# Extra indirect, strided and single-row DMA transfers at the tail of the fast path, on the Pool and SP queues

A Trainium2 kernel in raw Bass, reviewed for correctness before it was run.

## The reference

~~~python
import numpy as np
import jax
import jax.numpy as jnp
def _softmax(x, axis=-1):
    return jax.nn.softmax(x, axis=axis)
def _gelu(x):
    return jax.nn.gelu(x, approximate=True)
def _silu(x):
    return jax.nn.silu(x)
def _sigmoid(x):
    return jax.nn.sigmoid(x)
def _layernorm(x, axis=-1, eps=1e-05):
    m = jnp.mean(x, axis=axis, keepdims=True)
    v = jnp.var(x, axis=axis, keepdims=True)
    return (x - m) / jnp.sqrt(v + eps)
def _scatter_add(tgt, idx, src, axis=0):
    return tgt.at[idx].add(src)
def _segment_sum(src, seg, n):
    return jax.ops.segment_sum(src, seg, n)
kernel_name = 'mk_gnn_resnorm_d1_gnn_r8_3a8f78'
def setup_inputs(seed: int=0):
    np.random.seed(seed)
    _w = jnp.asarray
    def _rec_inputs():
        import jax
        import jax.numpy as jnp
        _gk = jax.random.key(seed)
        x = -8.776e-05 + 1 * jax.random.normal(jax.random.fold_in(_gk, 1), (6250, 256), jnp.float32)
        _s = jax.random.randint(jax.random.fold_in(_gk, 2), (100000,), 0, 6250, jnp.int32)
        _d = jax.random.randint(jax.random.fold_in(_gk, 3), (100000,), 0, 6250, jnp.int32)
        _loop = jnp.arange(6250, dtype=jnp.int32)
        src = jnp.concatenate([_s, _d, _loop])
        dst = jnp.concatenate([_d, _s, _loop])
        _o = jnp.argsort(dst, stable=True)
        src = src[_o]
        dst = dst[_o]
        edge_type_16 = jax.random.randint(jax.random.fold_in(_gk, 12), (206250,), 0, 16, jnp.int32)
        edge_weight1 = jax.random.uniform(jax.random.fold_in(_gk, 13), (206250, 1), jnp.float32, 0.0, 0.999998)
        return (x, src, dst, edge_type_16, edge_weight1)
    x, src, dst, edge_type_16, edge_weight1 = _rec_inputs()
    def _L0_gnn_setup():
        import jax, jax.numpy as jnp
        import numpy as np
        N_NODES = 2500
        N_EDGES = 40000
        NUM_RELS = 16
        IN_FEAT = 256
        OUT_FEAT = 256
        key = jax.random.key(seed)
        k_h, k_w, k_n, k_s, k_d, k_r = jax.random.split(key, 6)
        h = jax.random.normal(k_h, (N_NODES, IN_FEAT), dtype=jnp.float32)
        weight = jax.random.normal(k_w, (NUM_RELS, IN_FEAT, OUT_FEAT), dtype=jnp.float32)
        norm = jax.random.uniform(k_n, (N_EDGES, 1), dtype=jnp.float32)
        src = jax.random.randint(k_s, (N_EDGES,), 0, N_NODES, dtype=jnp.int32)
        dst = jax.random.randint(k_d, (N_EDGES,), 0, N_NODES, dtype=jnp.int32)
        rel_type = jax.random.randint(k_r, (N_EDGES,), 0, NUM_RELS, dtype=jnp.int32)
        return {'h': h, 'weight': weight, 'norm': norm, 'src': src, 'dst': dst, 'rel_type': rel_type}
    _L0_gnn_all = _L0_gnn_setup()
    _L0_gnn_in = {k: v for k, v in _L0_gnn_all.items() if k in ('weight',)}
    del _L0_gnn_all
    return {'x': x, 'src': src, 'dst': dst, 'edge_type_16': edge_type_16, 'edge_weight1': edge_weight1, 'L0_gnn_weight': _L0_gnn_in['weight']}
def reference(x, src, dst, edge_type_16, edge_weight1, L0_gnn_weight):
    import jax
    import jax.numpy as jnp
    def _L0_gnn_ref(h, weight, norm, src, dst, rel_type):
        import jax, jax.numpy as jnp
        import numpy as np
        N_NODES = 2500
        N_EDGES = 40000
        NUM_RELS = 16
        IN_FEAT = 256
        OUT_FEAT = 256
        transformed = jnp.einsum('ni,rio->rno', h, weight)
        msg = transformed[rel_type, src] * norm
        out = jax.ops.segment_sum(msg, dst, num_segments=h.shape[0])
        return out
    x = _layernorm(x + _L0_gnn_ref(x, L0_gnn_weight, edge_weight1, src, dst, edge_type_16), axis=-1)
    return x
_drawn_inputs = setup_inputs
def setup_inputs(seed=0):
    import zlib
    import numpy as np
    out = dict(_drawn_inputs(seed))
    spreads = {}
    factors = {}
    for name, (base, spread) in spreads.items():
        noise = np.random.default_rng([zlib.crc32(name.encode()), seed]).standard_normal(out[name].shape)
        drawn = base * np.exp(spread * noise) if base else spread * noise
        out[name] = jnp.asarray(drawn.astype(out[name].dtype))
    for name, factor in factors.items():
        out[name] = (out[name] * factor).astype(out[name].dtype)
    return out
~~~

## The kernel before

This version passed the check below.

Parts that the change does not touch are left out, as marked.

~~~python
from collections import namedtuple
from contextlib import ExitStack
from itertools import count
from math import ceil, sqrt
import concourse.bass as bass
from concourse import mybir
ALU = mybir.AluOpType
ACT = mybir.ActivationFunctionType
AX_X = mybir.AxisListType.X
F32 = mybir.dt.float32
F32R = mybir.dt.float32r
I32 = mybir.dt.int32
P = 128
EPS = 1e-5
SB = 128
UNIT = 1
SPREAD = 3.9
def windows(nodes, edges):
    degree = edges / nodes
    sigma = sqrt(degree)
    tiles = ceil((degree * SB + SPREAD * sigma * sqrt(SB)) / P)
    spans = []
# ... lines 23 to 42 left out
def build(nc, x, src, dst, rel, norm, weight, out):
    N, F = x.shape
    E = src.shape[0]
    R = weight.shape[0]
    KH = F // P
    NB = ceil(N / SB)
    LAST = N - (NB - 1) * SB
    WIN = windows(N, E)
    CT = len(WIN)
    CE = CT * P
    GN = 512 // R
    GROUPS = SB // GN
    OPEN = 2
    RING = 11
    WIDE_FROM, WIDE = 2, 17
    PARTS = ceil(N / GN)
    PT = 10
    BT = GROUPS * PT
    PART_EDGES = PT * P
    SHARED = 6
    DEGREE = E / N
    WMAX = max(end - first for first, end in WIN) * R
    SROW = 330
    SROWS = E // SROW
    SP = 125
    SC = SROWS // SP
    PACK = 125
    BOUNDS = PARTS - GROUPS
    HALF = BOUNDS // 2
    FIRST_AT, TOTAL_AT = 16, 212
    PAD_DST = 1 << 19
    assert CT <= BT and GROUPS % OPEN == 0 and PARTS == GROUPS * NB
    assert SROWS * SROW == E and SP * SC == SROWS and 2 * HALF == BOUNDS <= 192 and E % PACK == 0
    plan = [[Step(t, t, first, end, [(g, max(first, g * GN), min(end, (g + 1) * GN)) for g in range(GROUPS)
                                     if first < (g + 1) * GN and end > g * GN])
             for t, (first, end) in enumerate(WIN)]]
    for b in range(1, NB):
        steps = []
        for s in range(GROUPS):
            part, base = GROUPS * b + s, GN * s
            if part > GROUPS:
                steps.append(Step(PT * s, BT + s, base - SHARED, base, [(part - 1, base - SHARED, base)]))
            for j, (first, end) in enumerate(part_windows(DEGREE, min(GN, N - GN * part), PT)):
                steps.append(Step(PT * s + j, PT * s + j, base + first, base + end,
                                  [(part, base + first, base + end)]))
        plan.append(steps)
    LAST_TILES = len([1 for step in plan[NB - 1] if step.row >= BT - PT and step.column < BT])
    length = [len(steps) for steps in plan] + [BT, BT]
    start_of = [sum(length[:b]) for b in range(NB + 3)]
    flat = [(b, step) for b in range(NB) for step in plan[b]]
    opens, closes, row_done = {}, {}, {}
    for n, (b, step) in enumerate(flat):
        row_done[b, step.row] = n
        for part, _, _ in step.parts:
            opens.setdefault(part, n)
            closes[part] = n
    ends = list(range(len(flat)))
    ends_before = [sum(1 for end in ends if end < n) for n in range(len(flat))]
    slot_of, last_user, user = [], [], {}
    for n in range(len(flat)):
        later = n - start_of[WIDE_FROM]
        slot_of.append(n % RING if later < 0 else
                       (start_of[WIDE_FROM] + later % WIDE) % RING if later % WIDE < RING else later % WIDE)
        last_user.append(user.get(slot_of[n], -1))
        user[slot_of[n]] = n
    EVAC_LAG = 4
    LOWER_LAG = 9
    SLOTS = 3
    CONVERT, TURN, COPY, KEYS = range(4)
    FIRST_PREPARE = (14, 15, 16, 17)
    SECOND_PREPARE = (1, 2, 4, 6)
    PREPARE = (18, 21, 26, 31)
    AHEAD = 2
    SEEK_ROW, SEEK_GATHER, SEEK_EDGE, SEEK_TURN, SEEK_TABLE, SEEK_COUNTS, SEEK_COPY = 2, 8, 10, 9, 11, 12, 13
    WEIGHTS_AT = {12 + n * 23 // R: n for n in range(R)}
    WEIGHTS_BEFORE = 2
    SURE = 8
    CONFIRM = 3
    PRODUCT_FROM = 8
    NORM_AT = 10
    ENDED_AT, TOTAL_STEP, FLAG_AT = 12, 14, 18
    def products_at(b, t):
        if b == NB - 1:
            return 2 if PRODUCT_FROM <= t < PRODUCT_FROM + KH * R // 2 else 0
        def upto(t):
            return 0 if t < PRODUCT_FROM else ceil(KH * R * (t - PRODUCT_FROM + 1) / (length[b] - PRODUCT_FROM))
        return upto(t) - upto(t - 1)
    DIRECT = 4
    ET = 125
    NT = E // ET
    NR = 125
    NN = N // NR
    assert NT * ET == E and NN * NR == N and KH * P == F and ET <= P
    acc = nc.dram_tensor("acc", [N, F], F32, kind="Internal").ap()
    packed = nc.dram_tensor("packed", [4, E + PART_EDGES], I32, kind="Internal").ap()
    norm_i = norm.rearrange("e a -> (e a)").bitcast(I32)
    with ExitStack() as ctx:
        def sb(name, shape, dt=F32):
            return ctx.enter_context(nc.sbuf_tensor(name, shape, dt))
        fast = ExitStack()
        def sbf(name, shape, dt=F32):
            return fast.enter_context(nc.sbuf_tensor(name, shape, dt))
        def sem(name):
            return ctx.enter_context(nc.semaphore(name))
# ... lines 147 to 164 left out
        pad_i = sb("pad_i", [64, 2, PART_EDGES // 64], I32)
        raw = sb("raw", [BT, 4, P], I32)
        raw_f = sb("raw_f", [BT, 3, P])
        meta = sb("meta", [P, SLOTS, 4, BT])
        idx = sb("idx", [P, SLOTS, BT], I32)
        key_a = sb("key_a", [P, BT])
        key_all = sb("key_all", [P, BT])
        key = sb("key", [P, SLOTS, BT + GROUPS])
        key_in = sb("key_in", [P, BT + GROUPS])
        key_hit = sb("key_hit", [P, BT + GROUPS])
        tile_no = sb("tile_no", [P, PT])
        hits = sb("hits", [P, 1])
        total = sb("total", [P, 1])
        first_base = sb("first_base", [P, CT])
        first_width = sb("first_width", [P, CT])
        win_base = sb("win_base", [P, BT + GROUPS])
        win_width = sb("win_width", [P, BT + GROUPS])
        block_base = sb("block_base", [P, NB + 1])
        col_iota = sb("col_iota", [P, WMAX])
        rows = sb("rows", [P, BT, F])
        spread = sb("spread", [P, RING, WMAX])
        xr = sb("xr", [P, F])
        direct_idx = sb("direct_idx", [P, DIRECT], I32)
        z_rows = sb("z_rows", [P, 3, F])
        z, z_own, z_out = (z_rows[:, n, :] for n in range(3))
# ... lines 190 to 213 left out
        g_y = sb("g_y", [P, F])
        g_eq = sb("g_eq", [P, P])
        g_dup = sb("g_dup", [P, P])
        g_ndup = sb("g_ndup", [P, 1])
        g_to = sb("g_to", [P, 1])
        g_toi = sb("g_toi", [P, 1], I32)
        n_stat = sb("n_stat", [P, 6])
        n_mv = sb("n_mv", [P, 2])
        n_std = sb("n_std", [P, 1])
        n_rstd = sb("n_rstd", [P, 1])
        n_out = sb("n_out", [P, F])
        ps_a = ctx.enter_context(nc.psum_tensor("ps_a", [P, OPEN, KH, GN * R], F32))
        ps_m = ctx.enter_context(nc.psum_tensor("ps_m", [P, 512], F32))
        ps_i = ctx.enter_context(nc.psum_tensor("ps_i", [P, 512], F32))
        ps_z = ctx.enter_context(nc.psum_tensor("ps_z", [P, 2, 512], F32))
        spare = rows[:, CT:BT, :].rearrange("p t f -> p (t f)")
        hit_dst = spare[:, 0:2 * SROW].bitcast(I32).rearrange("p (q e) -> p q e", q=2)
        bound_row, first_tile, first_near = (spare[:, n:n + BOUNDS]
                                             for n in range(2 * SROW, 2 * SROW + 3 * BOUNDS, BOUNDS))
        over_below = below.rearrange("p c b -> p (c b)")
        over_w_raw = w_raw.rearrange("p a k n -> p (a k n)")
        fit = SC * BOUNDS // WMAX
        assert WIDE - RING <= fit + 2 * KH * F // WMAX
        def spread_at(n):
            later = slot_of[n] - RING
            if later < 0:
                return spread[:, slot_of[n], :]
            if later < fit:
                return over_below[:, later * WMAX:later * WMAX + WMAX]
            return over_w_raw[:, (later - fit) * WMAX:(later - fit) * WMAX + WMAX]
        hit_cmp = z_rows.rearrange("p n f -> p (n f)")[:, 0:2 * SROW].rearrange("p (q e) -> p q e", q=2)
        ps_f = ps_m[:, 256:512]
        iota = ps_i[:, 0:WMAX]
        ps_t = ps_m[:, 0:KH * P].rearrange("p (k e) -> p k e", k=KH)
        ps_d = ps_z[:, 1, 0:P]
        ps_r = ps_a[:, :, 0, :]
        ps_s = ps_z[:, 0, 0:F]
        general_weights_in = sem("general_weights_in")
        constants_made = sem("constants_made")
        acc_filled = sem("acc_filled")
        general_started = sem("general_started")
        tile_edges_in = sem("tile_edges_in")
        src_rows_in = sem("src_rows_in")
        dst_rows_in = sem("dst_rows_in")
        messages_turned = sem("messages_turned")
        messages_copied = sem("messages_copied")
        relation_multiplied = sem("relation_multiplied")
        relation_added = sem("relation_added")
        sums_made = sem("sums_made")
        rows_updated = sem("rows_updated")
        rows_stored = sem("rows_stored")
        general_steps = sem("general_steps")
        norm_rows_in = sem("norm_rows_in")
        norm_deviation_made = sem("norm_deviation_made")
        norm_variance_made = sem("norm_variance_made")
        norm_rows_made = sem("norm_rows_made")
        norm_rows_stored = sem("norm_rows_stored")
        tile_ended = sem("tile_ended")
        ticks = sem("ticks")
        samples_in = sem("samples_in")
        edges_packed = sem("edges_packed")
# ... lines 275 to 289 left out
        edges_turned = sem("edges_turned")
        edges_copied = sem("edges_copied")
        keys_made = sem("keys_made")
        spreads_made = sem("spreads_made")
        tiles_summed = sem("tiles_summed")
        a_upper_made = sem("a_upper_made")
        products_made = sem("products_made")
        own_rows_in = sem("own_rows_in")
        residual_added = sem("residual_added")
        upper_added = sem("upper_added")
        variance_steps = sem("variance_steps")
        deviation_made = sem("deviation_made")
        rows_normalised = sem("rows_normalised")
        rows_out = sem("rows_out")
        seek_steps = sem("seek_steps")
        flag_steps = sem("flag_steps")
        blocks_counted = sem("blocks_counted")
        count_ended = sem("count_ended")
        rstd_made = sem("rstd_made")
        key_steps = sem("key_steps")
        window_bases_made = sem("window_bases_made")
        window_widths_made = sem("window_widths_made")
        columns_made = sem("columns_made")
        optional_rows_in = sem("optional_rows_in")
        w_upper_made = sem("w_upper_made")
        w_lower_made = sem("w_lower_made")
        a_lower_made = sem("a_lower_made")
        rows_in = [sem(f"rows_in{n}") for n in range(GROUPS * SURE // 2)]
        late_in = [sem(f"late_in{s}") for s in range(GROUPS)]
        weights_in = [sem(f"weights_in{n}") for n in range(2)]
        block = ctx.enter_context(nc.Block())
        G = slice(0, ET)
        def wait(eng, s, b, per, more):
            if b * per + more > 0:
                eng.wait_ge(s, b * per + more)
        def blocks(eng, one):
            for k in range(NB + 2):
                one(k, k < NB, 1 <= k <= NB, 2 <= k)
        def signals(n):
            return ends_before[n] + 1 if n >= 0 else 0
        def prepared(b, t, step):
            if b == 0:
                return [1] if t == FIRST_PREPARE[step] else []
            found = [2] if b == 1 and t == SECOND_PREPARE[step] else []
            if t == PREPARE[step] and 3 <= b + AHEAD < NB:
                found.append(b + AHEAD)
            return found
        evacuated_at = {}
        for part, n in closes.items():
            evacuated_at.setdefault(n, []).append(part)
        def columns(b):
            return CT if b == 0 else BT
        def own_tiles(b):
            return [step.row for step in plan[b] if step.column < BT]
        def pair(row):
            return row // PT * (SURE // 2) + row % PT // 2
        def is_late(b, row):
            return row % PT >= SURE or (b == 0 and row == CT - 1)
        upto, so_far = {}, {}
        for b in range(NB):
            for row in own_tiles(b):
                if not is_late(b, row):
# ... lines 352 to 354 left out
        def arrives(b, row):
            return late_in[row // PT] if is_late(b, row) else rows_in[pair(row)]
        def arrival(b, row):
            if is_late(b, row):
                return late_in[row // PT], 16 if row == CT - 1 else 32
            return rows_in[pair(row)], upto[b, row]
        def fast_sync(sp):
            def load_edges(b):
                for s in range(GROUPS):
                    n = GROUPS * (b - 1) + s
                    first = sp.value_load(first_i[0:1, n:n + 1], min_val=0, max_val=E)
                    sp.dma_start(raw[PT * s:PT * s + PT, :, :],
                                 packed[:, bass.ds(first, PART_EDGES)].rearrange("a (j p) -> j a p", p=P)).then_inc(
                                     edges_in, 16)
            def raw_left(b):
                sp.wait_ge(edges_converted, b)
                sp.wait_ge(edges_turned, b)
            def load_weights(n):
                if n >= 2:
                    sp.wait_ge(w_lower_made, n - 1)
                sp.dma_start(w_raw[:, n % 2, :, :], weight[n, :, :].rearrange("(k p) n -> p k n", p=P)).then_inc(
                    weights_in[n % 2], 16)
            sp.dma_start(direct_idx[:, :], src[0:DIRECT * P].rearrange("(j p) -> p j", p=P),
                         allow_slow_non_contiguous=True).then_inc(direct_idx_in, 16)
            for a, v in enumerate((src, dst, rel, norm_i)):
                sp.dma_start(raw[0:CT, a, :], v[0:CE].rearrange("(j p) -> j p", p=P)).then_inc(edges_in, 16)
            sp.dma_start(sample_i[0:SP, :], dst.rearrange("(p c e) -> p c e", c=SC, e=SROW)[:, :, 0],
                         allow_slow_non_contiguous=True).then_inc(samples_in, 16)
            sp.dma_start(xr[:, :], x[0:SB, :]).then_inc(own_rows_in, 16)
            for n in range(WEIGHTS_BEFORE):
                load_weights(n)
            sp.wait_ge(first_edges_ready, 1)
            sp.wait_ge(edges_packed, 8 * 16)
            raw_left(1)
            load_edges(1)
            for n in range(WEIGHTS_BEFORE, R):
                load_weights(n)
            raw_left(2)
            load_edges(2)
            raw_left(3)
            load_edges(3)
            for b in range(1, NB):
                if b + 3 < NB:
                    raw_left(b + 3)
                    load_edges(b + 3)
                sp.wait_ge(rows_normalised, b)
                rows_of = min(SB, N - b * SB)
                sp.dma_start(out[(b - 1) * SB:b * SB, :], z_out[:, :]).then_inc(rows_out, 16)
                sp.dma_start(xr[0:rows_of, :], x[b * SB:b * SB + rows_of, :]).then_inc(own_rows_in, 16)
            sp.wait_ge(rows_normalised, NB)
            EVEN = LAST // 16 * 16
            sp.dma_start(out[(NB - 1) * SB:N - LAST + EVEN, :], z_out[0:EVEN, :]).then_inc(rows_out, 16)
            sp.dma_start(out[N - LAST + EVEN:N, :], z_out[EVEN:LAST, :]).then_inc(rows_out, 16)
            flag = uncounted(sp)
            sp.wait_ge(rows_out, (NB + 1) * 16)
            return flag
        def fast_pool(pool):
            pool.memset(ident[:, :], 0.0).then_inc(constants_made, 1)
            pool.iota(bound_row[:, :], [[GN, BOUNDS]], base=SB, channel_multiplier=0,
                      allow_small_or_imprecise_dtypes=True).then_inc(constants_made, 1)
            pool.iota(bound_col[:, :], [[GN * HALF, 2]], base=SB, channel_multiplier=GN,
                      allow_small_or_imprecise_dtypes=True).then_inc(constants_made, 1)
            pool.wait_ge(constants_made, 3)
            pool.affine_select(out=ident[:, :], in_=ident[:, :], compare_op=ALU.not_equal, fill=1.0,
                               base=0, pattern=[[-1, P]], channel_multiplier=1).then_inc(constants_made, 1)
            pool.iota(tile_no[:, :], [[1, PT]], base=0, channel_multiplier=0,
                      allow_small_or_imprecise_dtypes=True).then_inc(constants_made, 1)
            pool.memset(pad_i[:, 0, :], 0).then_inc(padding_made, 1)
            pool.memset(pad_i[:, 1, :], PAD_DST).then_inc(padding_made, 1)
            pool.iota(block_base[:, :], [[SB * R, NB + 1]], base=0, channel_multiplier=0,
                      allow_small_or_imprecise_dtypes=True).then_inc(constants_made, 1)
            pool.iota(col_iota[:, :], [[1, WMAX]], base=1, channel_multiplier=0,
                      allow_small_or_imprecise_dtypes=True).then_inc(constants_made, 1)
            for width, t0, t1 in runs([(step.end - step.first) * R for step in plan[0]]):
                pool.memset(first_width[:, t0:t1], float(width)).then_inc(window_widths_made, 1)
            gathered = [pool.alloc_register(f"gathered{s}") for s in range(GROUPS)]
            def gather(b, row, arrived):
                index = direct_idx[:, row:row + 1] if b == 0 and row < DIRECT else idx[:, b % SLOTS, row:row + 1]
                pool.indirect_dma_start(rows[:, row, :], None, x,
                                        bass.IndirectOffsetOnAxis(ap=index, axis=0)).then_inc(arrived, 16)
            def confirm(s):
                pool.wait_ge(late_in[s], gathered[s])
                pool.sem_inc(optional_rows_in, 1)
            def buffer_left(b, row):
                used = [row_done[b - 1, r] for r in ([row, row + 1] if row % PT == SURE else [row]) if (b - 1, r) in row_done]
                if used:
                    pool.wait_ge(tiles_summed, signals(max(used)))
            def gather_first():
                pool.wait_ge(direct_idx_in, 16)
                for t in range(CT):
                    if t == DIRECT:
                        pool.wait_ge(keys_made, 1)
                    if t == SEEK_GATHER:
                        pool.wait_ge(hit_row_made, 1)
                        for q in range(2):
                            pool.indirect_dma_start(hit_dst[0:HALF, q, :], None, dst.rearrange("(r e) -> r e", e=SROW),
                                                    bass.IndirectOffsetOnAxis(ap=hit_row_i[0:HALF, q:q + 1], axis=0),
                                                    bounds_check=SROWS - 1, oob_is_err=False).then_inc(hit_row_in, 16)
                    gather(0, t, arrives(0, t))
                for s in range(GROUPS):
                    pool.reg_mov(gathered[s], 32 if PT * s + PT <= CT else 16)
            def gather_block(b):
                pool.wait_ge(keys_made, b + 1)
                for row in own_tiles(b):
                    s, j = row // PT, row % PT
                    n = GROUPS * (b - 1) + s
                    if j <= SURE:
                        buffer_left(b, row)
                    if j == CONFIRM and n > 0:
                        confirm((s - 1) % GROUPS)
                    if j < SURE:
                        gather(b, row, arrives(b, row))
                    elif j == SURE:
                        tiles = pool.value_load(tiles_i[0:1, n:n + 1], min_val=-BOUNDS * P, max_val=BOUNDS * P)
                        with pool.If(tiles > SURE):
                            gather(b, row, late_in[s])
                            pool.reg_add(gathered[s], gathered[s], 16)
                            with pool.If(tiles > SURE + 1):
                                gather(b, row + 1, late_in[s])
                                pool.reg_add(gathered[s], gathered[s], 16)
            gather_first()
            pool.wait_ge(tile_counts_ready, 1)
            for b in range(1, NB):
                gather_block(b)
        def fast_vector(dve):
            seek_step = count(1)
            key_step = count(1)
            def done(ins):
                ins.then_inc(seek_steps, 1)
                dve.wait_ge(seek_steps, next(seek_step))
            def seek_samples():
                dve.wait_ge(samples_in, 16)
                done(dve.tensor_copy(sample[0:SP, :], sample_i[0:SP, :]))
                for c in range(SC):
                    dve.tensor_scalar(below[0:SP, c, :], bound_row[0:SP, :], sample[0:SP, c:c + 1], None,
                                      ALU.is_gt).then_inc(samples_compared, 1)
            B = slice(0, HALF)
            def seek_row():
                dve.wait_ge(samples_counted, 1)
                done(dve.tensor_scalar(hit_row[B, :], ps_f[B, 0:2], -1.0, 0.0, ALU.add, ALU.max))
                dve.tensor_copy(hit_row_i[B, :], hit_row[B, :]).then_inc(hit_row_made, 1)
            def seek_edge():
                dve.wait_ge(hit_row_in, 32)
                for q in range(2):
                    done(dve.tensor_scalar(hit_cmp[B, q, :], hit_dst[B, q, :], bound_col[B, q:q + 1], None, ALU.is_lt))
                    done(dve.reduce_sum(hit_cnt[B, q:q + 1], hit_cmp[B, q, :], axis=AX_X))
                dve.scalar_tensor_tensor(out=first_edge[B, :], in0=hit_row[B, :], scalar=float(SROW),
                                         in1=hit_cnt[B, :], op0=ALU.mult, op1=ALU.add).then_inc(first_edge_made, 1)
            def seek_table():
                dve.wait_ge(first_edge_turned, 2)
                done(dve.tensor_scalar(first_near[0:1, :], ps_f[0:1, FIRST_AT:FIRST_AT + BOUNDS], 1.0 / P,
                                       (1.0 - P) / (2 * P), ALU.mult, ALU.add))
                done(dve.tensor_scalar(first_tile[0:1, :], first_near[0:1, :], float(1 << 23), None, ALU.add))
                done(dve.tensor_scalar(first_near[0:1, :], first_tile[0:1, :], float(-(1 << 23)), None, ALU.add))
                dve.tensor_scalar(first_i[0:1, :], first_near[0:1, :], float(P), None, ALU.mult).then_inc(
                    first_edges_ready, 1)
                done(dve.tensor_tensor(tiles_row[0:1, 0:BOUNDS - 1], first_near[0:1, 1:BOUNDS],
# ... lines 512 to 515 left out
            def seek_copy():
                later = sorted({step.column: step for step in plan[2]}.items())
                for column, step in later:
                    dve.memset(win_base[:, column:column + 1], float(step.first * R - 1)).then_inc(window_bases_made, 1)
                    dve.memset(win_width[:, column:column + 1], float((step.end - step.first) * R)).then_inc(
                        window_bases_made, 1)
                dve.wait_ge(window_bases_made, len(first_runs) + 3 + 2 * len(later))
                dve.wait_ge(tile_counts_spread, 1)
                dve.tensor_copy(tiles_of[:, :], ps_f[:, FIRST_AT:FIRST_AT + BOUNDS]).then_inc(tile_counts_copied, 1)
# ... lines 525 to 527 left out
            def count_keys(upto, width, k):
                key_done(dve.tensor_tensor(key_in[:, 0:upto], key[:, k, 0:upto], width[:, :], ALU.is_le))
                key_done(dve.scalar_tensor_tensor(out=key_hit[:, 0:upto], in0=key[:, k, 0:upto], scalar=1.0,
                                                  in1=key_in[:, 0:upto], op0=ALU.is_ge, op1=ALU.mult))
                key_done(dve.reduce_sum(hits[:, :], key_hit[:, 0:upto], axis=AX_X))
                dve.tensor_tensor(total[:, :], total[:, :], hits[:, :], ALU.add).then_inc(blocks_counted, 1)
            def first_keys():
                dve.wait_ge(edges_copied, 1)
                m = meta[:, 0, :, 0:CT]
                dve.tensor_copy(idx[:, 0, 0:CT], m[:, 0, :]).then_inc(keys_made, 1)
                key_done(dve.scalar_tensor_tensor(out=key_a[:, 0:CT], in0=m[:, 1, :], scalar=float(R), in1=m[:, 2, :],
                                                  op0=ALU.mult, op1=ALU.add))
# ... lines 540 to 542 left out
            def keys(b):
                k = b % SLOTS
                dve.wait_ge(edges_copied, b + 1)
                m = meta[:, k, :, :]
                dve.tensor_copy(idx[:, k, :], m[:, 0, :]).then_inc(keys_made, 1)
                dve.wait_ge(blocks_counted, b)
                key_done(dve.scalar_tensor_tensor(out=key_a[:, :], in0=m[:, 1, :], scalar=float(R), in1=m[:, 2, :],
                                                  op0=ALU.mult, op1=ALU.add))
                base = block_base[:, b:b + 1]
                key_done(dve.scalar_tensor_tensor(out=key_all[:, :], in0=key_a[:, :], scalar=base,
                                                  in1=win_base[:, 0:BT], op0=ALU.subtract, op1=ALU.subtract))
                key_done(dve.scalar_tensor_tensor(out=key[:, k, BT:BT + GROUPS],
                                                  in0=key_a.rearrange("p (s j) -> p s j", j=PT)[:, :, 0], scalar=base,
                                                  in1=win_base[:, BT:BT + GROUPS], op0=ALU.subtract, op1=ALU.subtract))
                if b == 1:
                    dve.wait_ge(tile_counts_copied, 1)
                    key_done(dve.memset(key[:, k, BT:BT + 1], 0.0))
                for s in range(GROUPS):
                    n = GROUPS * (b - 1) + s
                    key_done(dve.scalar_tensor_tensor(out=key[:, k, PT * s:PT * s + PT], in0=tile_no[:, :],
                                                      scalar=tiles_of[:, n:n + 1], in1=key_all[:, PT * s:PT * s + PT],
                                                      op0=ALU.is_lt, op1=ALU.mult))
                count_keys(BT + GROUPS, win_width, k)
            def normalise(b):
                wait(dve, products_made, b, 1, -1)
# ... lines 568 to 591 left out
            def tile_block(b, sums, products, rows_):
                for t in range(length[b]):
                    n = start_of[b] + t
                    if b == NB - 2 and t == ENDED_AT:
                        dve.wait_ge(blocks_counted, NB)
                        dve.sem_inc(count_ended, 1)
                    if b == NB - 2 and t == FLAG_AT:
                        dve.wait_ge(flag_steps, 1)
                        dve.tensor_scalar(flag_f[:, :], ps_f[0:1, TOTAL_AT:TOTAL_AT + 1], float(E), None,
                                          ALU.not_equal).then_inc(flag_steps, 1)
                        dve.wait_ge(flag_steps, 2)
                        dve.tensor_copy(flag_i[:, :], flag_f[:, :]).then_inc(flag_steps, 1)
                    if sums:
                        if b == 0 and t in WEIGHTS_AT:
                            w = WEIGHTS_AT[t]
                            dve.wait_ge(w_upper_made, w + 1)
                            dve.tensor_tensor(w_parts[:, w, :, 1, :], w_raw[:, w % 2, :, :],
                                              w_parts[:, w, :, 0, :].bitcast(F32), ALU.subtract).then_inc(w_lower_made, 1)
                        for ahead in prepared(b, t, KEYS):
                            keys(ahead)
                        if b == 0 and t in seek:
                            seek[t]()
                        step = plan[b][t]
                        width = (step.end - step.first) * R
                        if last_user[n] >= 0:
                            dve.wait_ge(tiles_summed, signals(last_user[n]))
                        dve.tensor_scalar(spread_at(n)[:, 0:width], iota[:, 0:width],
                                          key[:, b % SLOTS, step.column:step.column + 1],
                                          meta[:, b % SLOTS, 3, step.row:step.row + 1],
                                          ALU.is_equal, ALU.mult).then_inc(spreads_made, 1)
                    for part in evacuated_at.get(n - LOWER_LAG, ()):
                        lower_part(part)
                    if rows_ and t == NORM_AT:
                        normalise(b)
            first_runs = runs([step.first * R for step in plan[0]])
# ... lines 627 to 632 left out
            dve.memset(eps_col[:, :], EPS).then_inc(columns_made, 1)
            dve.wait_ge(window_bases_made, len(first_runs) + 3)
            dve.wait_ge(window_widths_made, len(runs([step.end - step.first for step in plan[0]])))
            dve.wait_ge(constants_made, 6)
            dve.tensor_copy(iota, col_iota[:, :]).then_inc(columns_made, 1)
# ... lines 638 to 642 left out
        def runs(values):
            starts = [n for n, v in enumerate(values) if n == 0 or v != values[n - 1]]
            return [(values[n], n, m) for n, m in zip(starts, starts[1:] + [len(values)])]
        def fast_scalar(act):
            def convert_edges(b):
                wait(act, edges_in, b, 64, 64)
                wait(act, edges_turned, b, 1, 0)
                C = columns(b)
                act.activation(raw_f[0:C, :, :], raw[0:C, 0:3, :], ACT.Copy).then_inc(edges_converted, 1)
            def copy_edges(b):
                k, C = b % SLOTS, columns(b)
# ... lines 654 to 666 left out
            def evacuate(part):
                b, g = part // GROUPS, part % GROUPS
                act.wait_ge(tiles_summed, signals(closes[part]))
                if g == 0:
                    wait(act, products_made, b, 1, -1)
# ... lines 672 to 700 left out
        def fast_tensor(pe):
# ... lines 702 to 716 left out
            def seek_counts():
                pe.wait_ge(tile_counts_made, 1)
                pe.matmul(ps_f[:, FIRST_AT:FIRST_AT + BOUNDS], ones_row[0:1, :], tiles_row[0:1, :],
                          start=True, stop=True).then_inc(tile_counts_spread, 1)
            def turn_edges(b):
                wait(pe, edges_converted, b, 1, 1)
# ... lines 723 to 725 left out
                C = columns(b)
# ... lines 727 to 744 left out
            def tile_block(b, sums, products, rows_):
                done, arrived = 0, set()
                for t in range(length[b]):
                    if sums:
                        n, step = start_of[b] + t, plan[b][t]
                        if b == NB - 2 and t == TOTAL_STEP:
                            pe.wait_ge(count_ended, 1)
                            pe.matmul(ps_f[0:1, TOTAL_AT:TOTAL_AT + 1], total[:, :], ones[:, :], start=True,
                                      stop=True).then_inc(flag_steps, 1)
                        for ahead in prepared(b, t, TURN):
                            turn_edges(ahead)
# ... lines 756 to 781 left out
                        if n in ends:
                            ins.then_inc(tiles_summed, 1)
                    if products:
                        for _ in range(products_at(b, t)):
# ... lines 786 to 794 left out
        def general_sync(sp):
# ... lines 796 to 809 left out
            with sp.Fori(0, NN) as t:
                sp.dma_start(g_rows[0:NR, :], acc[bass.ds(t * NR, NR), :]).then_inc(norm_rows_in, 16)
                sp.wait_ge(norm_rows_made, t + 1)
                sp.sem_inc(ticks, 1)
                sp.dma_start(out[bass.ds(t * NR, NR), :], n_out[0:NR, :]).then_inc(norm_rows_stored, 16)
                sp.wait_ge(norm_rows_stored, t * 16 + 16)
                sp.sem_inc(ticks, 1)
        def general_pool(pool):
            pool.memset(earlier[:, :], 1.0).then_inc(constants_made, 1)
            pool.iota(rel_iota[:, :], [[1, R]], base=0, channel_multiplier=0,
                      allow_small_or_imprecise_dtypes=True).then_inc(constants_made, 1)
            pool.wait_ge(constants_made, 8)
            pool.affine_select(out=earlier[:, :], in_=earlier[:, :], compare_op=ALU.is_gt, fill=0.0,
# ... lines 823 to 827 left out
            with pool.Fori(0, NT) as i:
                pool.wait_ge(tile_edges_in, i * 64 + 64)
                pool.sem_inc(ticks, 1)
                pool.indirect_dma_start(g_rows[G, :], None, x, bass.IndirectOffsetOnAxis(ap=g_src[G, :], axis=0),
                                        bounds_check=last_row, oob_is_err=False).then_inc(src_rows_in, 16)
                pool.indirect_dma_start(g_cur[G, :], None, acc, bass.IndirectOffsetOnAxis(ap=g_dst[G, :], axis=0),
                                        bounds_check=last_row, oob_is_err=False).then_inc(dst_rows_in, 16)
                pool.wait_ge(rows_updated, i + 1)
                pool.sem_inc(ticks, 1)
                pool.indirect_dma_start(acc, bass.IndirectOffsetOnAxis(ap=g_toi[G, :], axis=0), g_cur[G, :], None,
                                        bounds_check=last_row, oob_is_err=False).then_inc(rows_stored, 16)
                pool.wait_ge(rows_stored, i * 16 + 16)
                pool.sem_inc(tile_ended, 1)
        def general_vector(dve):
# ... lines 842 to 879 left out
            L = slice(0, NR)
# ... lines 881 to 904 left out
        def general_tensor(pe):
            pe.wait_ge(general_weights_in, 16)
            with pe.Fori(0, NT) as i:
# ... lines 908 to 920 left out
                pe.wait_ge(relation_added, i * R + R)
                pe.matmul(ps_s[G, :], g_eq[G, 0:ET], g_y[G, :], start=True, stop=True).then_inc(sums_made, 1)
        @block.sync
        def _(sp):
# ... lines 925 to 947 left out
_INS = ["x", "src", "dst", "edge_type_16", "edge_weight1", "L0_gnn_weight"]
def kernel(**inputs):
# ... lines 950 to 954 left out
    for name in _INS:
        a = np.ascontiguousarray(inputs[name])
        arrays[f"in_{name}"] = a
        args.append(nc.dram_tensor(f"in_{name}", a.shape, mybir.dt.from_np(a.dtype), kind="ExternalInput").ap())
    out = nc.dram_tensor("out", inputs["x"].shape, F32, kind="ExternalOutput").ap()
# ... lines 960 to 962 left out
~~~

## The change

The change appends a set of transfers to the end of the fast path so that their cost can be read from a profile of the otherwise unchanged kernel. Pool issues row gathers over a range of partition counts, with and without a bounds check, then two half-row gathers and two plain loads. SP issues twelve one-row loads whose address comes from a register. All destinations are buffers the kernel has finished with (the last four slots of `rows`, and `raw` seen as fp32), and both engines wait for their transfers before leaving the fast path.

~~~diff
--- before.py
+++ after.py
@@ -240,8 +240,9 @@
                 return spread[:, slot_of[n], :]
             if later < fit:
                 return over_below[:, later * WMAX:later * WMAX + WMAX]
             return over_w_raw[:, (later - fit) * WMAX:(later - fit) * WMAX + WMAX]
+        single = raw[:, :, :].rearrange("j a p -> j (a p)").bitcast(F32)[:, 0:F]
         hit_cmp = z_rows.rearrange("p n f -> p (n f)")[:, 0:2 * SROW].rearrange("p (q e) -> p q e", q=2)
         ps_f = ps_m[:, 256:512]
         iota = ps_i[:, 0:WMAX]
         ps_t = ps_m[:, 0:KH * P].rearrange("p (k e) -> p k e", k=KH)
@@ -316,8 +317,10 @@
         a_lower_made = sem("a_lower_made")
         rows_in = [sem(f"rows_in{n}") for n in range(GROUPS * SURE // 2)]
         late_in = [sem(f"late_in{s}") for s in range(GROUPS)]
         weights_in = [sem(f"weights_in{n}") for n in range(2)]
+        sized_in = sem("sized_in")
+        single_in = sem("single_in")
         block = ctx.enter_context(nc.Block())
         G = slice(0, ET)
         def wait(eng, s, b, per, more):
             if b * per + more > 0:
@@ -400,14 +403,18 @@
                 sp.wait_ge(rows_normalised, b)
                 rows_of = min(SB, N - b * SB)
                 sp.dma_start(out[(b - 1) * SB:b * SB, :], z_out[:, :]).then_inc(rows_out, 16)
                 sp.dma_start(xr[0:rows_of, :], x[b * SB:b * SB + rows_of, :]).then_inc(own_rows_in, 16)
+            one = sp.value_load(direct_idx[0:1, 0:1], min_val=0, max_val=N - 16)
+            for n in range(12):
+                sp.dma_start(single[n:n + 1, :], x[bass.ds(one + n, 1), :]).then_inc(single_in, 16)
             sp.wait_ge(rows_normalised, NB)
             EVEN = LAST // 16 * 16
             sp.dma_start(out[(NB - 1) * SB:N - LAST + EVEN, :], z_out[0:EVEN, :]).then_inc(rows_out, 16)
             sp.dma_start(out[N - LAST + EVEN:N, :], z_out[EVEN:LAST, :]).then_inc(rows_out, 16)
             flag = uncounted(sp)
             sp.wait_ge(rows_out, (NB + 1) * 16)
+            sp.wait_ge(single_in, 12 * 16)
             return flag
         def fast_pool(pool):
             pool.memset(ident[:, :], 0.0).then_inc(constants_made, 1)
             pool.iota(bound_row[:, :], [[GN, BOUNDS]], base=SB, channel_multiplier=0,
@@ -475,8 +482,30 @@
             gather_first()
             pool.wait_ge(tile_counts_ready, 1)
             for b in range(1, NB):
                 gather_block(b)
+            pool.wait_ge(tiles_summed, signals(max(row_done[NB - 2, r] for r in range(BT - 4, BT) if (NB - 2, r) in row_done)))
+            free_rows, last_index = BT - 4, idx[:, 0, 0:1]
+            limit = pool.to_reg(N - 1)
+            sizes = ((P, False), (P, False), (P - 1, False), (P - 2, False), (120, False), (112, False), (96, False),
+                     (64, False), (32, False), (16, False), (P, True), (96, True))
+            for n, (size, bounded) in enumerate(sizes):
+                if n >= 4 and n % 4 == 0:
+                    pool.wait_ge(sized_in, 16 * n)
+                row = free_rows + n % 4
+                index = bass.IndirectOffsetOnAxis(ap=last_index[0:size, :], axis=0)
+                if bounded:
+                    pool.indirect_dma_start(rows[0:size, row, :], None, x, index, bounds_check=limit,
+                                            oob_is_err=False).then_inc(sized_in, 16)
+                else:
+                    pool.indirect_dma_start(rows[0:size, row, :], None, x, index).then_inc(sized_in, 16)
+            pool.wait_ge(sized_in, 16 * len(sizes))
+            for n in range(2):
+                pool.indirect_dma_start(rows[:, free_rows + n, 0:P], None, x.rearrange("n (a f) -> (n a) f", f=P),
+                                        bass.IndirectOffsetOnAxis(ap=last_index, axis=0)).then_inc(sized_in, 16)
+            pool.dma_start(rows[:, free_rows + 2, :], x[0:P, :]).then_inc(sized_in, 16)
+            pool.dma_start(rows[:, free_rows + 3, :], x[P:2 * P, :]).then_inc(sized_in, 16)
+            pool.wait_ge(sized_in, 16 * (len(sizes) + 4))
         def fast_vector(dve):
             seek_step = count(1)
             key_step = count(1)
             def done(ins):
~~~

## The check

The check is the build for the chip, then a run in the instruction-level simulator with its race detector on. The run must end, and the outputs must be finite and agree with the reference within bounds. The ways it can end:

A. it passes
B. a data race: two accesses to the same memory (SBUF, PSUM or DRAM) that nothing orders, a PSUM bank conflict among them
C. a semaphore race: a wait that different increments can meet, or an increment or clear that is not ordered with a wait and can change what the wait sees
D. deadlock or hang: instructions wait on each other for ever, whether the build finds the cycle, the simulator stops, or the run times out
E. NaN or inf turns up in an output or on the way
F. wrong values: finite, but they differ from the reference by more than the check allows
G. a read of memory that was never written or still holds another tile's data, or an access out of bounds
H. the build refuses the kernel: no space, an operand or instruction that the hardware rules do not allow, or a check of the builder such as low-precision accumulation
I. the chip stops the program with an error

## The review, before the run

The figures used are N=6250, E=206250, R=16, so NB=49, CT=35, GN=32, GROUPS=4, PT=10, BT=40 and LAST=106.

**Pool destinations, `rows` 36..39.** Block 47 is the last full user.
- The wait is `signals(max(row_done[NB - 2, r] ...))`. PE completes in order, so it covers all PE reads of these slots in block 47.
- The older gathers are ordered too. Rows 36 and 37 go through `rows_in`, PE and `tiles_summed`. Rows 38 and 39 go through `confirm(3)`, which runs in block 48 at s=0, j=3.
- The early aliases in `spare` (`hit_dst`, `bound_row`, `first_near`) were already overwritten by block 1's gathers.

**Does block 48 use rows 36..39?** This place deserves the least trust, because `part_windows` is not shown.
- Part 195 has 6250 − 32·195 = 10 nodes, about 330 edges.
- Adding 3.9·5.74·√10 ≈ 71 for spread and up to 127 for floor alignment gives about 528 edges, at most five tiles. That is rows 30..34.
- The old code never calls `confirm(3)` after block 48, so the last part has no late rows 38 or 39. `LAST_TILES` also implies a shortened list.
- More than six tiles would race with PE, but the arithmetic leaves room.

**`sized_in`.**
- Slots repeat every four transfers. The waits at n=4 and n=8 ask for 64 and 128, exactly everything issued so far, so no partial sum can satisfy them.
- The closing waits are 192 and 16·16=256, with 12+4 transfers issued.
- The last four transfers go to four different slots after the wait for 192.

**Indices.**
- `idx[:, 0, 0:1]` is slot 48 % 3 = 0, so it holds block 48's first tile. Pool has passed `keys_made >= 49`, and no later block rewrites it.
- Values are below 6250, legal for `x` and for the 12500-row view of 128 columns. That view merges contiguous dimensions.
- Partition counts of index and output agree for every size, 127 and 126 included. The general path already gathers 125 rows.

**SP destinations, `raw[0:12]`, first 256 words.**
- The last load is `load_edges(48)` at b=45. Its readers are ACT `convert_edges(48)` and PE `turn_edges(48)`.
- No new `raw_left(49)` appears, but SP has just passed `rows_normalised >= 48`, reached in trip k=49.
- In trip 46, DVE `keys(48)` waited `edges_copied >= 49`. That copy follows `edges_turned`, which follows `edges_converted`, which follows `edges_in`. The chain orders both readers and the old DMA before the new writes.
- Each transfer has its own partition, and nothing reads `single`.

**Register address.**
- `direct_idx` was awaited by Pool long before, and the same chain reaches SP.
- The offset is at most 6234+11, inside 6250.
- `max_val=N - 16` relies on `src[0]` not being among the top 15 nodes, a chance of about 0.24% for a random draw.

**`single_in`.** Twelve transfers give 192, and the wait is for 192, before SP leaves the fast path.

**Deadlock.** Pool's new wait comes after every gather and every needed `confirm` has been issued. PE can therefore finish block 47 without anything more from Pool. In the fast path no other engine waits for the new semaphores.

**Build.**
- No new SBUF or PSUM is allocated, and only two semaphores are added.
- The `rearrange` and `bitcast` forms match existing ones. `value_load` and `bass.ds` on SP are already used in `load_edges`.
- `pool.to_reg` is not visible elsewhere in the shown code, which is a small risk.
- No DMA touches PSUM or casts, since source and destination are both fp32.

**Numerics.** `z_out`, `xr`, `acc` and the flag are untouched, and no new destination is read.

Chances: A 88%, B 4%, C 1%, D 1%, E 0.5%, F 0.5%, G 2%, H 2.5%, I 0.5%.

Forecast: A

## The result

The version passed the check. It also gave the right result on a Trainium2 chip.

## Which parts matter

Each of these was run through the same check:

- the change without its part at lines 404 to 404 (from `sp.wait_ge(rows_normalised, NB)`) of the kernel before: deadlocked ("DeadlockException: Deadlock detected! / simulate(): machine quiescent with 5 timeline(s) still parked — deadlock: /   core 0 I-2651: parked on SemWait { wait: SyncWait { sync_type: semaphore, id: 189, ant_name: Some("single_in"), wait_mode: sem_ge_imm, wait_value: Some(192), wait_reg: None }, receive_overhead_ns: 0 }")
- the change without its part at lines 479 to 479 (from `def fast_vector(dve):`) of the kernel before: passed the check

## Why

The version holds because the added transfers write only into buffers the kernel has finished with, and each new semaphore is waited on at the full count of what was issued.

**`rows` 36..39 (Pool).** The last full user is block 47. Pool first waits on `tiles_summed` for `signals(max(row_done[NB - 2, r] ...))`, the last matmul step that reads those rows. The older gathers into rows 38 and 39 are closed by `confirm((s - 1) % GROUPS)`, called in block 48 at s=0, j=3, which waits on `late_in[3]`. Block 48's last part has 10 nodes, and the review's arithmetic gives it at most five tiles, rows 30..34. `part_windows` is not printed, but the race detector found no conflict on this run. Taking the row maximum from an earlier block would have let a gather overwrite rows that the PE may still have to read (not run).

**`sized_in`.** Slots repeat every four transfers. The waits at n=4 and n=8 ask for 64 and 128, everything issued so far. The closing waits ask for 192 and 256, with 12 and 16 transfers issued. The Trainium skill's page "DMA: Bandwidth & Descriptors" says that when transfers share a semaphore, an intermediate count does not show whose bytes have landed. A smaller wait such as `16 * (n - 3)` would therefore not prove that the slot was free (not run).

**Index column.** `idx[:, 0, 0:1]` is slot 48 % 3 = 0. Pool has passed `pool.wait_ge(keys_made, b + 1)` for b=48, and no later block rewrites that slot.

**`raw` as `single` (SP).** The last load into `raw` is `load_edges(48)`. The new writes follow `sp.wait_ge(rows_normalised, b)` with b=48. DVE reaches that count after `keys(48)`, which waited for `edges_copied` at 49. The lines joining `edges_copied` to the readers of `raw`, and those that raise `rows_normalised`, are partly or wholly left out. The passing run without Pool's block tests this part alone.

**`single_in`.** In code order, the twelve `dma_start` calls stand before `sp.wait_ge(rows_normalised, NB)`, and `sp.wait_ge(single_in, 12 * 16)` stands later, just before `return flag`. With the issuing part taken out, that later wait has no increment left to meet it. The run stopped with SP's wait on `single_in` at 192 parked. Twelve completions of 16 give exactly 192. The tool counts five parked timelines but prints one, so what held the other four is not shown.

**No dependence on Pool's block.** Without it the kernel passed. No other engine waits for `sized_in`, and the outputs do not need those transfers.

**Not settled.** Nothing reads the new destinations, so the check cannot tell whether the transferred rows are correct. The passing run met no out-of-bounds load starting at row `src[0]` for this input; whether `max_val=N - 16` is itself enforced is not shown, and other inputs were not run. Dropping a closing wait while keeping its transfers was not run either.

## On a chip

The kernel also gave the right result on a Trainium2 chip, so its outputs are settled for that run. By the code, nothing reads the added destinations, so neither run shows that those bytes arrived correctly, and neither result printed above gives the transfers' cost.

## The review in hindsight

The forecast was right. The deciding step was to pair every new wait with its count: "Twelve transfers give 192, and the wait is for 192". The run with the issuing loop taken out parked on exactly that value. The remark that "no other engine waits for the new semaphores" agrees with the run that passed without Pool's block.

The ordering of `raw` through `rows_normalised`, `keys(48)` and `edges_copied` was the other necessary step. The place named as least trusted, block 48's use of rows 36..39, was argued by tile arithmetic without sight of `part_windows`, and produced no race.

One step was looser than it reads. The aliases in `spare` were called "already overwritten by block 1's gathers". `bound_row`, `first_tile` and `first_near` reach into rows 38 and 39, and those rows are gathered only under `pool.If(tiles > SURE)`. What orders them is that the DVE seek steps come in block 0, several with a `done` wait, well before the `keys(48)` whose `keys_made` count Pool waits for. The conclusion is unaffected.

## What to carry to other kernels

When transfers are added along with a closing wait, count the issued increments against the waited value and treat the two as one edit; here the wait without its transfers deadlocked. When several transfers share a semaphore and reuse slots, wait for the sum of everything issued, because the DMA page says an intermediate count does not tell which bytes landed. When finished buffers are borrowed, find the last reader and also the last transfer into them, and name the wait that covers each.
